# Attention stage rescheduled: the order of scores, exponentials, weight transposes, value products and the first output projection across the tensor, scalar and vector engines

A Trainium2 kernel in raw Bass, reviewed for correctness before it was run.

## The reference

~~~python
import numpy as np
import jax
import jax.numpy as jnp
def _softmax(x, axis=-1):
    return jax.nn.softmax(x, axis=axis)
def _gelu(x):
    return jax.nn.gelu(x, approximate=True)
def _silu(x):
    return jax.nn.silu(x)
def _sigmoid(x):
    return jax.nn.sigmoid(x)
def _layernorm(x, axis=-1, eps=1e-05):
    m = jnp.mean(x, axis=axis, keepdims=True)
    v = jnp.var(x, axis=axis, keepdims=True)
    return (x - m) / jnp.sqrt(v + eps)
def _scatter_add(tgt, idx, src, axis=0):
    return tgt.at[idx].add(src)
def _segment_sum(src, seg, n):
    return jax.ops.segment_sum(src, seg, n)
kernel_name = 'mk_perceiver_d1_seqx_r2_4997ce'
def setup_inputs(seed: int=0):
    np.random.seed(seed)
    _w = jnp.asarray
    def _rec_inputs():
        import jax
        import jax.numpy as jnp
        _rk = jax.random.key(seed)
        x = -0.0003929 + 0.9999 * jax.random.normal(jax.random.fold_in(_rk, 1), (1, 256, 512), jnp.float32)
        _lenS = 256 - jax.random.randint(jax.random.fold_in(_rk, 7), (1,), 0, max(1, 256 // 4) + 1, jnp.int32)
        _lenS2 = 25088 - jax.random.randint(jax.random.fold_in(_rk, 8), (1,), 0, max(1, 25088 // 4) + 1, jnp.int32)
        _ctx_1024P = jax.random.normal(jax.random.fold_in(_rk, 11), (1, 16, 512), jnp.float32)
        _ctx_1024c = jax.random.dirichlet(jax.random.fold_in(_rk, 511), 0.3 * jnp.ones((16,), jnp.float32), (1, 25088))
        _ctx_1024t = jnp.einsum('bsk,bkd->bsd', _ctx_1024c, _ctx_1024P)
        _ctx_1024t = _ctx_1024t * jax.lax.rsqrt(jnp.mean(jnp.square(_ctx_1024t)) + 1e-12) * 0.953939
        ctx_1024 = 2.81802e-05 + 1.00001 * (_ctx_1024t + 0.3 * jax.random.normal(jax.random.fold_in(_rk, 611), (1, 25088, 512), jnp.float32))
        return (x, ctx_1024)
    x, ctx_1024 = _rec_inputs()
    def _L0_xattn_setup():
        import jax, jax.numpy as jnp
        import numpy as np
        DIM = 512
        SCALE_DIM = 4
        QK_DIM = DIM // SCALE_DIM
        B, S = (4, 2048)
        key = jax.random.key(seed)
        ks = jax.random.split(key, 8)
        std = 1.0 / np.sqrt(DIM)
        return {'q': jax.random.normal(ks[0], (B, S, DIM), jnp.float32), 'k': jax.random.normal(ks[1], (B, S, DIM), jnp.float32), 'v': jax.random.normal(ks[2], (B, S, DIM), jnp.float32), 'Wq': jax.random.normal(ks[3], (QK_DIM, DIM), jnp.float32) * std, 'bq': jnp.zeros((QK_DIM,), jnp.float32), 'Wk': jax.random.normal(ks[4], (QK_DIM, DIM), jnp.float32) * std, 'bk': jnp.zeros((QK_DIM,), jnp.float32), 'Wv': jax.random.normal(ks[5], (DIM, DIM), jnp.float32) * std, 'bv': jnp.zeros((DIM,), jnp.float32)}
    _L0_xattn_all = _L0_xattn_setup()
    _L0_xattn_in = {k: v for k, v in _L0_xattn_all.items() if k in ('Wq', 'bq', 'Wk', 'bk', 'Wv', 'bv')}
    del _L0_xattn_all
    def _L0_attn_setup():
        import jax, jax.numpy as jnp
        import numpy as np
        import math
        D_MODEL, D_C, D_R, NH = (512, 128, 32, 16)
        HD = D_MODEL // NH
        B, T = (2, 1024)
        def _rope_tables(T, d_R):
            inv_freq = 1.0 / 10000.0 ** (jnp.arange(0, d_R, 2, dtype=jnp.float32) / d_R)
            t = jnp.arange(T, dtype=jnp.float32)
            freqs = jnp.outer(t, inv_freq)
            return (jnp.cos(freqs), jnp.sin(freqs))
        def _rotary_apply(x, cos, sin):
            d = x.shape[-1]
            x1, x2 = (x[..., :d // 2], x[..., d // 2:])
            return jnp.concatenate([x1 * cos - x2 * sin, x2 * cos + x1 * sin], axis=-1)
        key = jax.random.key(seed)
        ks = jax.random.split(key, 8)
        s = lambda fan_in: 1.0 / math.sqrt(fan_in)
        return {'x': jax.random.normal(ks[0], (B, T, D_MODEL), jnp.float32), 'W_kv_down': jax.random.normal(ks[1], (D_MODEL, D_C), jnp.float32) * s(D_MODEL), 'W_k_up': jax.random.normal(ks[2], (D_C, D_MODEL), jnp.float32) * s(D_C), 'W_v_up': jax.random.normal(ks[3], (D_C, D_MODEL), jnp.float32) * s(D_C), 'W_q': jax.random.normal(ks[4], (D_MODEL, D_MODEL), jnp.float32) * s(D_MODEL), 'W_q_rope': jax.random.normal(ks[5], (D_MODEL, D_R), jnp.float32) * s(D_MODEL), 'W_k_rope': jax.random.normal(ks[6], (D_C, D_R), jnp.float32) * s(D_C), 'W_o': jax.random.normal(ks[7], (D_MODEL, D_MODEL), jnp.float32) * s(D_MODEL)}
    _L0_attn_all = _L0_attn_setup()
    _L0_attn_in = {k: v for k, v in _L0_attn_all.items() if k in ('W_kv_down', 'W_k_up', 'W_v_up', 'W_q', 'W_q_rope', 'W_k_rope', 'W_o')}
    del _L0_attn_all
    def _L0_ffn_setup():
        import jax, jax.numpy as jnp
        import numpy as np
        B, S, H, E, D = (4, 2048, 512, 8, 128)
        key = jax.random.key(seed)
        k0, k1, k2, k3, k4 = jax.random.split(key, 5)
        scale_h = 1.0 / np.sqrt(H)
        scale_d = 1.0 / np.sqrt(D)
        return {'x': jax.random.normal(k0, (B, S, H), dtype=jnp.float32), 'gate_w': jax.random.normal(k1, (E, H), dtype=jnp.float32) * scale_h, 'wg': jax.random.normal(k2, (E, H, D), dtype=jnp.float32) * scale_h, 'wu': jax.random.normal(k3, (E, H, D), dtype=jnp.float32) * scale_h, 'wd': jax.random.normal(k4, (E, D, H), dtype=jnp.float32) * scale_d}
    _L0_ffn_all = _L0_ffn_setup()
    _L0_ffn_in = {k: v for k, v in _L0_ffn_all.items() if k in ('gate_w', 'wg', 'wu', 'wd')}
    del _L0_ffn_all
    return {'x': x, 'ctx_1024': ctx_1024, 'L0_xattn_Wq': _L0_xattn_in['Wq'], 'L0_xattn_bq': _L0_xattn_in['bq'], 'L0_xattn_Wk': _L0_xattn_in['Wk'], 'L0_xattn_bk': _L0_xattn_in['bk'], 'L0_xattn_Wv': _L0_xattn_in['Wv'], 'L0_xattn_bv': _L0_xattn_in['bv'], 'L0_attn_W_kv_down': _L0_attn_in['W_kv_down'], 'L0_attn_W_k_up': _L0_attn_in['W_k_up'], 'L0_attn_W_v_up': _L0_attn_in['W_v_up'], 'L0_attn_W_q': _L0_attn_in['W_q'], 'L0_attn_W_q_rope': _L0_attn_in['W_q_rope'], 'L0_attn_W_k_rope': _L0_attn_in['W_k_rope'], 'L0_attn_W_o': _L0_attn_in['W_o'], 'L0_ffn_gate_w': _L0_ffn_in['gate_w'], 'L0_ffn_wg': _L0_ffn_in['wg'], 'L0_ffn_wu': _L0_ffn_in['wu'], 'L0_ffn_wd': _L0_ffn_in['wd']}
def reference(x, ctx_1024, L0_xattn_Wq, L0_xattn_bq, L0_xattn_Wk, L0_xattn_bk, L0_xattn_Wv, L0_xattn_bv, L0_attn_W_kv_down, L0_attn_W_k_up, L0_attn_W_v_up, L0_attn_W_q, L0_attn_W_q_rope, L0_attn_W_k_rope, L0_attn_W_o, L0_ffn_gate_w, L0_ffn_wg, L0_ffn_wu, L0_ffn_wd):
    import jax
    import jax.numpy as jnp
    def _L0_xattn_ref(q, k, v, Wq, bq, Wk, bk, Wv, bv):
        import jax, jax.numpy as jnp
        import numpy as np
        DIM = 512
        SCALE_DIM = 4
        QK_DIM = DIM // SCALE_DIM
        B, S = (4, 2048)
        scale = jnp.asarray(np.sqrt(QK_DIM), q.dtype)
        qp = jnp.einsum('bsd,ed->bse', q, Wq) + bq
        kp = jnp.einsum('bsd,ed->bse', k, Wk) + bk
        vp = jnp.einsum('bsd,ed->bse', v, Wv) + bv
        z = jnp.einsum('bqe,bke->bqk', qp, kp)
        z = jax.nn.sigmoid(z / scale)
        return jnp.einsum('bqk,bkd->bqd', z, vp)
    def _L0_attn_ref(x, W_kv_down, W_k_up, W_v_up, W_q, W_q_rope, W_k_rope, W_o):
        import jax, jax.numpy as jnp
        import numpy as np
        import math
        D_MODEL, D_C, D_R, NH = (512, 128, 32, 16)
        HD = D_MODEL // NH
        B, T = (2, 1024)
        def _rope_tables(T, d_R):
            inv_freq = 1.0 / 10000.0 ** (jnp.arange(0, d_R, 2, dtype=jnp.float32) / d_R)
            t = jnp.arange(T, dtype=jnp.float32)
            freqs = jnp.outer(t, inv_freq)
            return (jnp.cos(freqs), jnp.sin(freqs))
        def _rotary_apply(x, cos, sin):
            d = x.shape[-1]
            x1, x2 = (x[..., :d // 2], x[..., d // 2:])
            return jnp.concatenate([x1 * cos - x2 * sin, x2 * cos + x1 * sin], axis=-1)
        Bb, Tt, _ = x.shape
        cos, sin = _rope_tables(Tt, D_R)
        cos = cos[None]
        sin = sin[None]
        c_kv = x @ W_kv_down
        k_rope = _rotary_apply(c_kv @ W_k_rope, cos, sin)
        k = (c_kv @ W_k_up).reshape(Bb, Tt, NH, HD)
        v = (c_kv @ W_v_up).reshape(Bb, Tt, NH, HD)
        q = (x @ W_q).reshape(Bb, Tt, NH, HD)
        q_rope = _rotary_apply(x @ W_q_rope, cos, sin)
        scale = math.sqrt(HD + D_R)
        scores = jnp.einsum('bqhd,bkhd->bhqk', q, k)
        scores = scores + jnp.einsum('bqr,bkr->bqk', q_rope, k_rope)[:, None]
        scores = scores / scale
        causal = jnp.triu(jnp.ones((Tt, Tt), dtype=bool), k=1)
        scores = jnp.where(causal[None, None], -jnp.inf, scores)
        w = jax.nn.softmax(scores, axis=-1)
        attn = jnp.einsum('bhqk,bkhd->bqhd', w, v).reshape(Bb, Tt, D_MODEL)
        return attn @ W_o
    def _L0_ffn_ref(x, gate_w, wg, wu, wd):
        import jax, jax.numpy as jnp
        import numpy as np
        B, S, H, E, D = (4, 2048, 512, 8, 128)
        b, s, h = x.shape
        xf = x.reshape(-1, h)
        logits = jnp.einsum('th,eh->te', xf, gate_w)
        expert_idx = jnp.argmax(logits, axis=-1)
        onehot = jax.nn.one_hot(expert_idx, gate_w.shape[0], dtype=x.dtype)
        g = jnp.einsum('th,ehd->etd', xf, wg)
        u = jnp.einsum('th,ehd->etd', xf, wu)
        inter = jnp.square(jax.nn.relu(g)) * u
        inter = inter * onehot.T[:, :, None]
        out = jnp.einsum('etd,edh->th', inter, wd)
        return out.reshape(b, s, h)
    x = x + _L0_xattn_ref(_layernorm(x, axis=-1), ctx_1024, ctx_1024, L0_xattn_Wq, L0_xattn_bq, L0_xattn_Wk, L0_xattn_bk, L0_xattn_Wv, L0_xattn_bv)
    x = x + _L0_attn_ref(_layernorm(x, axis=-1), L0_attn_W_kv_down, L0_attn_W_k_up, L0_attn_W_v_up, L0_attn_W_q, L0_attn_W_q_rope, L0_attn_W_k_rope, L0_attn_W_o)
    x = x + _L0_ffn_ref(_layernorm(x, axis=-1), L0_ffn_gate_w, L0_ffn_wg, L0_ffn_wu, L0_ffn_wd)
    return x
_drawn_inputs = setup_inputs
def setup_inputs(seed=0):
    import zlib
    import numpy as np
    out = dict(_drawn_inputs(seed))
    spreads = {'L0_xattn_bq': (0.0, 0.385), 'L0_xattn_bk': (0.0, 0.1), 'L0_xattn_bv': (0.0, 0.1)}
    factors = {'L0_attn_W_kv_down': 8.0,
     'L0_attn_W_k_up': 8.0,
     'L0_attn_W_v_up': 8.0,
     'L0_attn_W_q': 8.0,
     'L0_attn_W_q_rope': 8.0,
     'L0_attn_W_k_rope': 8.0,
     'L0_attn_W_o': 8.0,
     'L0_ffn_gate_w': 8.0,
     'L0_ffn_wg': 8.0,
     'L0_ffn_wu': 8.0,
     'L0_ffn_wd': 8.0}
    for name, (base, spread) in spreads.items():
        noise = np.random.default_rng([zlib.crc32(name.encode()), seed]).standard_normal(out[name].shape)
        drawn = base * np.exp(spread * noise) if base else spread * noise
        out[name] = jnp.asarray(drawn.astype(out[name].dtype))
    for name, factor in factors.items():
        out[name] = (out[name] * factor).astype(out[name].dtype)
    return out
~~~

## The kernel before

This version passed the check below.

Parts that the change does not touch are left out, as marked.

~~~python
from contextlib import ExitStack
import concourse.bass as bass
from concourse import mybir
ALU = mybir.AluOpType
ACT = mybir.ActivationFunctionType
F32 = mybir.dt.float32
F32R = mybir.dt.float32r
BF16 = mybir.dt.bfloat16
U32 = mybir.dt.uint32
AX_X = mybir.AxisListType.X
P = 128
T = 256
D = 512
TILE = 2048
EPS = 1e-5
SC = 1.0 / float(P) ** 0.5
HALF = (slice(0, TILE // 2), slice(TILE // 2, TILE))
UNITS = [(0, list(range(8))), (1, list(range(4))), (0, list(range(8, 16)))] + \
    [(1, list(range(4 * k, 4 * k + 4))) for k in range(1, 4)]
NU = len(UNITS)
class Steps:
    def __init__(self, sem, names, inc=1):
# ... lines 23 to 33 left out
def half(r):
    return slice(r * P, r * P + P)
def flat(t):
    return t.rearrange("p a b -> p (a b)")
def signals(nc, ctx, NB):
    def steps(name, names, inc=1):
        return Steps(ctx.enter_context(nc.semaphore("s_" + name)), names, inc)
    s = Named()
    tiles, last = range(NB), NB - 1
    halves = [(b, k) for b in tiles for k in range(2)]
    pairs = [(p, u) for p in range(NU) for u in range(2)]
    s.dx = [steps(f"dx{r}", ["x"], 16) for r in range(2)]
    s.dwk, s.did, s.dbk, s.dwq, s.dwq2, s.dwo = (steps(n, ["w"], 16) for n in ("dwk", "did", "dbk", "dwq", "dwq2", "dwo"))
    s.dt = [steps(f"dt{k}", [b for b in tiles if b != 1], 16) for k in range(2)]
    s.dtb = [steps(f"dt{k}b", [1], 16) for k in range(2)]
    s.dn0 = steps("dn0", tiles, 16)
    s.dn1 = steps("dn1", [b for b in tiles if b != 1], 16)
    s.dn1b = steps("dn1b", [1], 16)
    s.dlate = steps("dlate", range(10), 16)
    s.dup = steps("dup", range(10), 16)
    s.dwd = [steps(f"dwd{k}", [k, k + 2], 16) for k in range(2)]
    s.dout = steps("dout", range(3), 16)
    s.wz = steps("wz", ["wz"])
    s.pz = steps("pz", ["zacc", "one"])
    s.eps = steps("eps", ["eps"])
    s.sq0 = steps("sq0", ["sq"])
    s.wkh, s.wkl = steps("wkh", ["w"]), steps("wkl", ["w"])
    s.ln = steps("ln", [(n, "first", r) for r in range(2) for n in ("stats", "aggr")] + ["eps", "rec", "mul", "add", "inv"] +
                 [(n, m) for m in range(4) for n in ("stats", "aggr", "eps", "rec", "add", "inv")])
    s.lnq = steps("lnq", ["first", 0, 1, 2, 3])
    s.lnh = steps("lnh", [("first", 0), ("first", 1), 0, 1, 2, 3])
    s.lnt = steps("lnt", [("first", 0), ("first", 1), 0, (1, 0), (1, 1), (1, 2), (1, 3), 2, 3])
    s.lne_a = steps("lne_a", ["first", 1, 2, 3])
    s.lne_v = steps("lne_v", ["first", 0, 1])
    s.th, s.tl, s.nh, s.nl = (steps(n, halves) for n in ("th", "tl", "nh", "nl"))
    s.kw = steps("kw", range(2))
    s.kl = steps("kl", ["kl"])
    s.kp, s.kph, s.kpl = (steps(n, tiles) for n in ("kp", "kph", "kpl"))
    s.qp, s.qph, s.qpl = (steps(n, ["q"]) for n in ("qp", "qph", "qpl"))
    s.s, s.zf = steps("s", halves), steps("zf", halves)
    s.zh, s.zl, s.za = (steps(n, tiles) for n in ("zh", "zl", "za"))
    s.av, s.avh = (steps(n, range(NB - 2)) for n in ("av", "avh"))
    s.uph, s.upl = (steps(n, range(10)) for n in ("uph", "upl"))
    s.wqh, s.wql, s.woh, s.wol = (steps(n, range(2)) for n in ("wqh", "wql", "woh", "wol"))
    s.zs, s.zs1, s.zr = (steps(n, ["z"]) for n in ("zs", "zs1", "zr"))
    s.xb = steps("xb", range(2))
    s.av0, s.av1 = steps("av0", ["y"]), steps("av1", ["y"])
    s.ya = steps("ya", [0, (1, 0), (1, 1)])
    s.yt, s.yt_e, s.yt_l = (steps(n, [0, (1, 0), (1, 1)]) for n in ("yt", "yt_e", "yt_l"))
    s.xp = steps("xp", range(2))
    s.x1 = steps("x1", range(4))
    s.cs = steps("cs", range(2))
    s.hqh, s.hql, s.ck, s.ckv, s.qr, s.kr, s.k, s.v, s.ve = (
        steps(n, range(2)) for n in ("hqh", "hql", "ck", "ckv", "qr", "kr", "k", "v", "ve"))
    s.ka = steps("ka", [(0, 0), (0, 1), (0, 2), (0, 3), (1, 0), (1, 1), (1, 2), (1, 3)])
    s.rt = steps("rt", [(r, k) for r in range(2) for k in range(3)])
    s.ro = steps("ro", [(r, u) for r in range(2) for u in range(2)])
    s.q = steps("q", range(4))
    s.qaa = steps("qaa", [(t, i) for t in range(4) for i in (0, 2)])
    s.qav = steps("qav", [(t, i) for t in range(4) for i in (1, 3)])
    s.ss, s.mx, s.tr = (steps(n, pairs) for n in ("ss", "mx", "tr"))
    s.ex = steps("ex", [(p, u, c) for p, u in pairs for c in range(4 // (UNITS[p][0] + 1))])
    s.wta = steps("wta", [(0, 0), (2, 0), (3, 0), (4, 0), (5, 0), (5, 1)])
    s.wtv = steps("wtv", [(0, 1), (1, 0), (1, 1), (2, 1), (3, 1), (4, 1)])
    s.pv = steps("pv", range(NU))
    s.rc = steps("rc", [("inv", 0), ("wide", 0), ("inv", 1), ("wide", 1)])
    s.rr, s.rrs, s.ah, s.ae, s.al, s.wo = (steps(n, range(2)) for n in ("rr", "rr_s", "ah", "ae", "al", "wo"))
    s.lneh, s.lnel, s.lg = (steps(n, range(2)) for n in ("lne_h", "lne_l", "lg"))
    s.gt = steps("gt", [(n, r) for r in range(2) for n in ("copy", "max", "index", "float", "hot", "wide")])
    rk = [(0, 0), (0, 1), (1, 0), (1, 1)]
    s.gu = steps("gu", [(r, k, j) for r, k in rk for j in range(2)])
    s.gm, s.g2, s.it, s.fold = (steps(n, rk) for n in ("gm", "g2", "it", "fold"))
    s.pair = steps("pair", rk)
    s.four = steps("four", range(2))
    s.ti, s.tx, s.tih, s.til, s.om = (steps(n, range(2)) for n in ("ti", "tx", "tih", "til", "om"))
    s.ith, s.itl = (steps(n, [(r, g) for r in range(2) for g in range(4)]) for n in ("ith", "itl"))
    s.wdh, s.wdl = (steps(n, range(4)) for n in ("wdh", "wdl"))
    s.wd = steps("wd", [0, (1, "wide"), (1, 0), (1, 1)])
    s.x2 = steps("x2", ["x"])
    s.o = steps("o", range(3))
    return s
def program(nc, x, ctxn, ctxt, wkt, wqt, wvt, bqk, bv, kvd, kup, vup, wq, qrope, krope, wo, gate, wg, wu, wd,
            cossin, ident, mask, iota, out):
    NB = ctxn.shape[0] // D
    last = NB - 1
    with ExitStack() as ctx:
        s = signals(nc, ctx, NB)
        def sb(name, shape, dt=F32):
            return ctx.enter_context(nc.sbuf_tensor(name, shape, dt))
        def several(name, n, shape, dt=F32):
            with ExitStack() as group:
                return [group.enter_context(nc.sbuf_tensor(f"{name}{i}", shape, dt)) for i in range(n)]
        def once(name, shape, dt=F32):
            with nc.sbuf_tensor(name, shape, dt) as t:
                return t
        ps = [ctx.enter_context(nc.psum_tensor(f"ps{i}", [P, 1024], F32)) for i in range(4)]
        def bank(i):
            return ps[i // 2][:, 512 * (i % 2):512 * (i % 2) + 512]
        bqk_s = sb("bqk_s", [P, 2])
        st = sb("st", [P, 64])
        sq = sb("sq", [1, 8])
        zcol = sb("zcol", [P, 2])
        one_s = sb("one_s", [P, 1])
        eps_s = sb("eps_s", [P, 1])
        gate_s = sb("gate_s", [P, 4, 8])
        io_s = sb("io_s", [P, 8])
        sm_s = sb("sm_s", [P, 12, 8])
        lg = sb("lg", [P, 2, 8])
        mx = sb("mx", [P, 2, 8])
        ix = sb("ix", [P, 2, 8], U32)
        ixf = sb("ixf", [P, 2])
        oh = sb("oh", [P, 2, 8])
        sb("fill", [P, 40])
        id_s = sb("id_s", [P, P])
        x_s = sb("x_s", [P, 2, D])
        h_s = sb("h_s", [P, 2, D])
        yTh = once("yTh", [P, 4, T], F32R)
        hT = sb("hT", [P, 4, T])
        yTl = once("yTl", [P, 4, T], F32R)
        eexp, rr = (t[:] for t in several("er", 2, [P, D]))
        eexp = eexp.rearrange("p (h o) -> p h o", o=32)
        zacc = sb("zacc", [P, 1024])
        wz = once("wz", [P, 512], BF16)
        zsum = sb("zsum", [P, T])
        w_s = several("w", 4, [P, 512])
        hot = several("hot", 2, [P, 8, P])
        wvh = sb("wvh", [P, 4, D], F32R)
# ... lines 161 to 173 left out
        def sm(name, shape, dt=F32):
            return stream.enter_context(nc.sbuf_tensor(name, shape, dt))
# ... lines 176 to 198 left out
        wo_s = once("wo_s", [P, 4, D])
        wol = sb("wol", [P, 4, D], F32R)
        woh = sb("woh", [P, 4, D], F32R)
        wds = [sb(f"wds{i}", [P, 1024]) for i in range(2)]
# ... lines 203 to 209 left out
        def sa(name, shape, dt=F32):
            return att.enter_context(nc.sbuf_tensor(name, shape, dt))
# ... lines 212 to 216 left out
        rt = rtx.enter_context(nc.sbuf_tensor("rt", [32, 3, 2, T], F32))
        cs2 = rtx.enter_context(nc.sbuf_tensor("cs2", [64, 2, T], F32))
# ... lines 219 to 248 left out
        SB, TB = ((4, 6), (5, 7)), (0, 3)
        UB, IB = ((5, 7), (4, 0)), (6, 3)
        IC = (bank(3)[:, 0:P], bank(2)[:, 0:P])
        SIDES = ((2, slice(0, T)), (5, slice(T, D)))
# ... lines 253 to 271 left out
        def sbank(p, u):
            return bank(SB[p % 2][u])
        def weights_t(p, u):
            return (s.wta if (p, u) in s.wta.value else s.wtv).of((p, u))
        block = ctx.enter_context(nc.Block())
        @block.sync
# ... lines 278 to 346 left out
        def _(e):
# ... lines 348 to 428 left out
            def output_weights(k):
                n = slice(2 * k, 2 * k + 2)
                copy(flat(woh[:, n]), flat(wo_s[:, n])).then_inc(*s.woh.mark(k))
            def root(m):
                e.wait_ge(*s.ln.of(("aggr", m)))
                e.activation(col(m, 14), col(m, 9), ACT.Sqrt, bias=eps_s[:]).then_inc(*s.lnq.mark(m))
# ... lines 435 to 446 left out
                e.wait_ge(*s.q.of(t))
                for i in (0, 2):
                    copy(qa[64 * (i % 2):64 * (i % 2) + 32, 2 * t + i // 2, :],
                         bank(bk)[32 * i:32 * i + 32, 0:T]).then_inc(*s.qaa.mark((t, i)))
            table(ACT.Sqrt)
            e.wait_ge(*s.av0.of("y"))
            copy(y_s[:, 0, :], bank(4)).then_inc(*s.ya.mark(0))
            sum_turned(0, 0, slice(0, 4), 6)
            e.wait_ge(*s.dwo.of("w"))
            output_weights(0)
            root(0)
            e.wait_ge(*s.av1.of("y"))
            for w, cols in enumerate((slice(0, T), slice(T, D))):
                copy(y_s[:, 1, cols], bank(5)[:, cols]).then_inc(*s.ya.mark((1, w)))
            for w in range(2):
                sum_turned((1, w), 1, slice(2 * w, 2 * w + 2), (7, 4)[w])
            output_weights(1)
            e.wait_ge(*s.dlate.of(9))
            for w, f in enumerate((-0.125, 1.0)):
                copy(cs2[:, w, :], cs_s[:], f).then_inc(*s.cs.mark(w))
            e.wait_ge(*s.lne_v.of(0))
            copy(hqh[:, :, half(0)], hT[:, :, half(0)]).then_inc(*s.hqh.mark(0))
            latent(0, 1)
            root(1)
            e.wait_ge(*s.lnt.of((1, 3)))
            copy(hT[:, 2:4, half(1)], chunks(7)[:, 2:4], 2.0).then_inc(*s.lne_a.mark(1))
            e.wait_ge(*s.lne_v.of(1))
            e.wait_ge(*s.lne_a.of(1))
            copy(hqh[:, :, half(1)], hT[:, :, half(1)]).then_inc(*s.hqh.mark(1))
            e.wait_ge(*s.k.of(0))
            key_copies(0, 4, range(1))
            latent(1, 5)
            key_copies(0, 4, range(1, 4))
            value_copy(0, 6)
            table(ACT.Exp)
            e.wait_ge(*s.k.of(1))
            key_copies(1, 3, range(2))
            query_copies(0, 1)
            query_copies(1, 5)
            key_copies(1, 3, range(2, 4))
            value_copy(1, 0)
            def exps(p):
                qt, heads = UNITS[p]
                n, cs = P * (qt + 1), 4 // (qt + 1)
                for u in range(2):
                    w, k = w_s[2 * (p % 2) + u], 2 * p + u
                    e.wait_ge(*s.mx.of((p, u)))
                    if p >= 2:
                        e.wait_ge(*s.tr.of((p - 2, u)))
                    for c in range(cs):
                        h = heads[u + 2 * c]
                        e.activation(w[:, n * c:n * c + n], sbank(p, u)[:, n * c:n * c + n], ACT.Exp,
                                     bias=sm_s[:, k, 4 + c:5 + c], scale=-1.0,
                                     accum_out=esum[:, qt, h:h + 1]).then_inc(*s.ex.mark((p, u, c)))
            def weights_out(p, u):
                e.wait_ge(*s.tr.of((p, u)))
                if p >= 2:
                    e.wait_ge(*s.pv.of(p - 2))
                copy(wT[2 * (p % 2) + u][:], bank(TB[u])).then_inc(*s.wta.mark((p, u)))
            query_copies(2, 2)
            exps(0)
            query_copies(3, 1)
            weights_out(0, 0)
            exps(1)
            exps(2)
            weights_out(2, 0)
            exps(3)
            weights_out(3, 0)
            exps(4)
            e.wait_ge(*s.rr.of(0))
            copy(rr, bank(0)).then_inc(*s.rrs.mark(0))
            weights_out(4, 0)
            exps(5)
            table(ACT.Sqrt)
            weights_out(5, 0)
            weights_out(5, 1)
            root(2)
            e.wait_ge(*s.rr.of(1))
            e.wait_ge(*s.ae.of(0))
            copy(rr, bank(4)).then_inc(*s.rrs.mark(1))
            def norm_high(r, bk):
                e.wait_ge(*s.lnt.of(2 + r))
                copy(hTh[:, :, half(r)], chunks(bk), 2.0).then_inc(*s.lneh.mark(r))
            def norm_full(r, bk):
                e.wait_ge(*s.lnel.of(r))
                copy(hT[:, :, half(r)], chunks(bk), 2.0).then_inc(*s.lne_a.mark(2 + r))
            def down_high(k):
                e.wait_ge(*s.dwd[k % 2].of(k))
                copy(flat(wdh[:, 2 * k:2 * k + 2]), wds[k % 2][:]).then_inc(*s.wdh.mark(k))
            def square(r, k):
                e.wait_ge(*s.gu.of((r, k, 0)))
                e.wait_ge(*s.gt.of(("hot", r)))
                for i in range(4):
                    x_ = 4 * k + i
                    m = e.activation(gm[k][:, half(i)], bank(UB[k][0])[:, half(i)], ACT.Relu, scale=oh[:, r, x_:x_ + 1])
                m.then_inc(*s.gm.mark((r, k)))
                e.wait_ge(*s.gm.of((r, k)))
                if r:
                    e.wait_ge(*s.it.of((r - 1, k)))
                e.activation(g2[k][:], gm[k][:], ACT.Square).then_inc(*s.g2.mark((r, k)))
            def turned(r):
                e.wait_ge(*s.ti.of(r))
                copy(tih[r][:], bank(IB[r])[:, 0:P]).then_inc(*s.tih.mark(r))
            norm_high(0, 6)
            norm_full(0, 6)
            root(3)
            e.wait_ge(*s.wo.of(1))
            down_high(0)
            down_high(1)
            square(0, 0)
            norm_high(1, 2)
            norm_full(1, 2)
            square(0, 1)
            down_high(2)
            down_high(3)
            square(1, 0)
            turned(0)
            square(1, 1)
            turned(1)
        @block.vector
        def _(e):
            def split_t(b, k):
                n = HALF[k]
                e.wait_ge(*t_landed(b, k).of(b))
                e.wait_ge(*s.th.of((b, k)))
                if b == 1:
                    e.wait_ge(*(s.kl.of("kl") if k == 0 else s.kp.of(0)))
                e.tensor_tensor(tl[:, n], raw_t(b)[:, n], th[:, n], ALU.subtract).then_inc(*s.tl.mark((b, k)))
            def split_n(b, k):
                e.wait_ge(*n_landed(b, k).of(b))
                e.wait_ge(*s.nh.of((b, k)))
                if k == 0 and b >= 2:
                    e.wait_ge(*s.av.of(b - 2))
                if k == 1 and 1 <= b < last:
                    e.wait_ge(*s.avh.of(b - 1))
                if (b, k) == (last, 1):
                    e.wait_ge(*s.kp.of(last))
                e.tensor_tensor(n_part(nl, tl, b, k), raw_n(b, k), n_part(nh, th, b, k),
                                ALU.subtract).then_inc(*s.nl.mark((b, k)))
# ... lines 586 to 668 left out
            def output_weights(k):
                n = slice(2 * k, 2 * k + 2)
                e.wait_ge(*s.woh.of(k))
                e.tensor_tensor(flat(wol[:, n]), flat(wo_s[:, n]), flat(woh[:, n]), ALU.subtract).then_inc(*s.wol.mark(k))
            def norm_stats(m, bk):
                r = m % 2
# ... lines 675 to 698 left out
                n = half(r)
                e.wait_ge(*s.kr.of(r))
                if r == 0:
                    e.wait_ge(*s.cs.of(1))
                for k in range(2):
                    a = bank(bk)[32 * k:32 * k + 32, 0:T].rearrange("p (w n) -> p w n", w=2)
                    e.tensor_tensor(rt[:, k, :, n], a, cs2[32 * k:32 * k + 32, :, n],
                                    ALU.mult).then_inc(*s.rt.mark((r, k)))
                e.wait_ge(*s.rt.of((r, 1)))
                e.tensor_tensor(rt[:, 2, :, n], rt[:, 0, :, n], rt[:, 1, :, n], ALU.add).then_inc(*s.rt.mark((r, 2)))
            def spread(r, u):
                n = half(r)
                if u == 0:
                    e.wait_ge(*s.rt.of((r, 2)))
                d = qk[64 * u + 32:64 * u + 64, :, n].rearrange("p (w s) n -> p w s n", w=2)
                a = rt[:, 2, :, n].rearrange("p w (o n) -> p w o n", o=1).to_broadcast([32, 2, 8, P])
                e.tensor_copy(d, a).then_inc(*s.ro.mark((r, u)))
            def query_copies(t, bk):
                e.wait_ge(*s.q.of(t))
                for i in (1, 3):
                    e.tensor_copy(qa[64 * (i % 2):64 * (i % 2) + 32, 2 * t + i // 2, :],
                                  bank(bk)[32 * i:32 * i + 32, 0:T]).then_inc(*s.qav.mark((t, i)))
            sum_turned(0)
            e.wait_ge(*s.zs1.of("z"))
            e.tensor_copy(zcol[:], bank(0)[:, 0:2]).then_inc(*s.zr.mark("z"))
            e.wait_ge(*s.zr.of("z"))
            e.wait_ge(*s.dlate.of(9))
            for r in range(2):
                e.scalar_tensor_tensor(out=x_s[:, r, :], in0=bv_s[:], scalar=zcol[:, r:r + 1], in1=x_s[:, r, :],
                                       op0=ALU.mult, op1=ALU.add).then_inc(*s.xb.mark(r))
            output_weights(0)
            e.wait_ge(*s.xp.of(0))
            e.wait_ge(*s.xb.of(1))
            norm_stats(0, 2)
            norm_rows(0)
            sum_turned(1)
            e.wait_ge(*s.lnt.of(0))
            e.tensor_scalar(hT[:, :, half(0)], chunks(0), 2.0, None, ALU.mult).then_inc(*s.lne_v.mark(0))
            output_weights(1)
            query_low(0)
            e.wait_ge(*s.xp.of(1))
            norm_stats(1, 3)
            norm_rows(1)
            e.wait_ge(*s.lnt.of((1, 1)))
            e.tensor_scalar(hT[:, 0:2, half(1)], chunks(0)[:, 0:2], 2.0, None, ALU.mult).then_inc(*s.lne_v.mark(1))
            rope(0, 2)
            query_low(1)
            spread(0, 0)
            spread(0, 1)
            rope(1, 7)
            spread(1, 0)
            query_copies(0, 1)
            query_copies(1, 5)
            spread(1, 1)
            def maxima(p):
                c = 4 // (UNITS[p][0] + 1)
                for u in range(2):
                    e.wait_ge(*s.ss.of((p, u)))
                    e.tensor_reduce(sm_s[:, 2 * p + u, 4:4 + c], sbank(p, u).rearrange("p (c n) -> p c n", c=c),
                                    AX_X, ALU.min).then_inc(*s.mx.mark((p, u)))
            def weights_out(p, u):
                e.wait_ge(*s.tr.of((p, u)))
                if p in (2, 3):
                    e.wait_ge(*s.pv.of(p - 2))
                e.tensor_copy(wT[2 * (p % 2) + u][:], bank(TB[u])).then_inc(*s.wtv.mark((p, u)))
            def sums(qt):
                p = max(p for p in range(NU) if UNITS[p][0] == qt)
                e.wait_ge(*s.ex.of((p, 1, 3 if qt == 0 else 1)))
                e.reciprocal(einv[:, qt, :], esum[:, qt, :]).then_inc(*s.rc.mark(("inv", qt)))
                e.wait_ge(*s.rc.of(("inv", qt)))
                e.tensor_copy(eexp, einv[:, qt, :].rearrange("p (h o) -> p h o", o=1).to_broadcast([P, 16, 32])
                              ).then_inc(*s.rc.mark(("wide", qt)))
            src = [bank(1 + qt).rearrange("p (t n) -> p t n", t=4) for qt in range(2)]
            r4 = rr[:].rearrange("p (t n) -> p t n", t=4)
            def out_high(qt):
                e.wait_ge(*s.rrs.of(qt))
                e.wait_ge(*s.pv.of(2 if qt == 0 else 5))
                e.tensor_tensor(aTh[:, :, half(qt)], src[qt], r4, ALU.mult).then_inc(*s.ah.mark(qt))
            def out_low(qt):
                n = half(qt)
                e.tensor_tensor(aT[:, :, n], src[qt], r4, ALU.mult).then_inc(*s.ae.mark(qt))
                e.wait_ge(*s.ae.of(qt))
                e.tensor_tensor(aTl[:, :, n], aT[:, :, n], aTh[:, :, n], ALU.subtract).then_inc(*s.al.mark(qt))
            maxima(0)
            query_copies(2, 2)
            query_copies(3, 1)
            maxima(1)
            weights_out(0, 1)
            maxima(2)
            weights_out(1, 0)
            weights_out(1, 1)
            maxima(3)
            weights_out(2, 1)
            sums(0)
            maxima(4)
            weights_out(3, 1)
            out_high(0)
            maxima(5)
            out_low(0)
            weights_out(4, 1)
            sums(1)
            e.wait_ge(*s.wo.of(0))
            norm_stats(2, 6)
            norm_rows(2)
            out_high(1)
            out_low(1)
            def norm_low(r, bk):
                n = half(r)
                e.wait_ge(*s.lneh.of(r))
                e.scalar_tensor_tensor(out=hTl[:, :, n], in0=chunks(bk), scalar=2.0, in1=hTh[:, :, n],
                                       op0=ALU.mult, op1=ALU.subtract).then_inc(*s.lnel.mark(r))
            def down_low(k):
                n = slice(2 * k, 2 * k + 2)
                e.wait_ge(*s.wdh.of(k))
                e.tensor_tensor(flat(wdl[:, n]), wds[k % 2][:], flat(wdh[:, n]), ALU.subtract).then_inc(*s.wdl.mark(k))
            def route(r, bk):
                e.wait_ge(*s.lg.of(r))
                e.tensor_copy(lg[:, r, :], bank(bk)[:, 0:8]).then_inc(*s.gt.mark(("copy", r)))
                e.wait_ge(*s.gt.of(("copy", r)))
                e.max(mx[:, r, :], lg[:, r, :]).then_inc(*s.gt.mark(("max", r)))
                e.wait_ge(*s.gt.of(("max", r)))
                e.max_index(ix[:, r, :], mx[:, r, :], lg[:, r, :]).then_inc(*s.gt.mark(("index", r)))
                e.wait_ge(*s.gt.of(("index", r)))
                e.tensor_copy(ixf[:, r:r + 1], ix[:, r, 0:1]).then_inc(*s.gt.mark(("float", r)))
                e.wait_ge(*s.gt.of(("float", r)))
                e.tensor_scalar(oh[:, r, :], io_s[:], ixf[:, r:r + 1], None, ALU.is_equal).then_inc(*s.gt.mark(("hot", r)))
                e.tensor_copy(ixw[r][:], ixf[:, r:r + 1].to_broadcast([P, P])).then_inc(*s.gt.mark(("wide", r)))
            def inter(r, k):
                e.wait_ge(*s.g2.of((r, k)))
                e.wait_ge(*s.gu.of((r, k, 1)))
                if r:
                    e.wait_ge(*s.fold.of((r - 1, k)))
                e.tensor_tensor(flat(it[:, 4 * k:4 * k + 4]), bank(UB[k][1]), g2[k][:], ALU.mult).then_inc(*s.it.mark((r, k)))
            def fold(r, k):
                e.wait_ge(*s.it.of((r, k)))
                e.tensor_tensor(itp[:], it[:, 4 * k:4 * k + 2, :], it[:, 4 * k + 2:4 * k + 4, :], ALU.add
                                ).then_inc(*s.pair.mark((r, k)))
                e.wait_ge(*s.pair.of((r, k)))
                if k == 0:
                    e.tensor_tensor(itc[r][:], itp[:, 0, :], itp[:, 1, :], ALU.add).then_inc(*s.fold.mark((r, k)))
                else:
                    e.tensor_tensor(itn[:], itp[:, 0, :], itp[:, 1, :], ALU.add).then_inc(*s.four.mark(r))
                    e.wait_ge(*s.four.of(r))
                    e.wait_ge(*s.fold.of((r, 0)))
                    e.tensor_tensor(itc[r][:], itc[r][:], itn[:], ALU.add).then_inc(*s.fold.mark((r, k)))
            def hot_turned(r):
                e.wait_ge(*s.tx.of(r))
                a = IC[r].rearrange("p (o n) -> p o n", o=1).to_broadcast([P, 8, P])
                n = io_s[:].rearrange("p (e o) -> p e o", o=1).to_broadcast([P, 8, P])
                e.tensor_tensor(hot[r][:], a, n, ALU.is_equal).then_inc(*s.om.mark(r))
            def turned(r):
                e.wait_ge(*s.tih.of(r))
                e.tensor_tensor(til[r][:], bank(IB[r])[:, 0:P], tih[r][:], ALU.subtract).then_inc(*s.til.mark(r))
            def dealt(r, g):
                w = slice(2 * g, 2 * g + 2)
                if g == 0:
                    e.wait_ge(*s.om.of(r))
                    e.wait_ge(*s.til.of(r))
                for o, a, step in ((ith, tih, s.ith), (itl, til, s.itl)):
                    a = a[r][:].rearrange("p (o n) -> p o n", o=1).to_broadcast([P, 2, P])
                    e.tensor_tensor(o[r][:, w, :], hot[r][:, w, :], a, ALU.mult).then_inc(*step.mark((r, g)))
            def result(i, r, step, b, cols):
# ... lines 861 to 896 left out
        def _(e):
            def mm(o, w, x, start, stop):
                return e.matmul(o, w, x, start=start, stop=stop)
            KEYS = [(wkh, th), (wkl, th), (wkh, tl)]
# ... lines 901 to 1119 left out
            query(1, 5)
            e.wait_ge(*s.rt.of((0, 2)))
            query(2, 2)
            def head_scores(p):
                qt, heads = UNITS[p]
                n = P * (qt + 1)
                for i, h in enumerate(heads):
                    u, k = h % 2, i // 2
                    rows = slice(64 * u, 64 * u + 64)
                    mm(sbank(p, u)[:, n * k:n * k + n], qa[rows, h // 2, half(qt)], ka[rows, h // 2, 0:n],
                       i < 2, False)
                c = 512 // n
                for u in range(2):
                    o = sbank(p, u).rearrange("p (c n) -> p c n", c=c)[:, :, n - P:n]
                    mm(o, mk_s[:, 1, :], mk_s[:, 0:1, :].to_broadcast([P, c, P]), False, True).then_inc(*s.ss.mark((p, u)))
            def weights_turn(p):
                for u in range(2):
                    e.wait_ge(*s.ex.of((p, u, 4 // (UNITS[p][0] + 1) - 1)))
                    if p:
                        e.wait_ge(*weights_t(p - 1, u))
                    for c in range(4):
                        m = e.transpose(bank(TB[u])[:, c * P:c * P + P], w_s[2 * (p % 2) + u][:, c * P:c * P + P], id_s[:])
                    m.then_inc(*s.tr.mark((p, u)))
            def head_values(p):
                qt, heads = UNITS[p]
                for kt in range(qt + 1):
                    for i, h in enumerate(heads):
                        u, t, d = h % 2, h // 4, 32 * (h % 4)
                        c = (i // 2) * (qt + 1) + kt
                        m = mm(bank(1 + qt)[d:d + 32, t * P:t * P + P], v_s[:, kt, 32 * h:32 * h + 32],
                               wT[2 * (p % 2) + u][:, c * P:c * P + P], (t, kt) == (0, 0), (t, kt) == (3, qt))
                m.then_inc(*s.pv.mark(p))
            def sums_spread(qt, bk):
                e.wait_ge(*s.rc.of(("wide", qt)))
                for t in range(4):
                    m = e.transpose(bank(bk)[:, P * t:P * t + P], eexp[:, 4 * t:4 * t + 4, :].rearrange("p h o -> p (h o)"),
                                    id_s[:])
                m.then_inc(*s.rr.mark(qt))
            def project_o(r, bk):
                n = half(r)
                e.wait_ge(*s.ah.of(r))
                for i, (t, w) in enumerate(((aTh, woh), (aTh, wol), (aTl, woh))):
                    if i == 2:
                        e.wait_ge(*s.al.of(r))
                    for c in range(4):
                        m = mm(bank(bk), t[:, c, n], w[:, c, :], (i, c) == (0, 0), (i, c) == (2, 3))
                m.then_inc(*s.wo.mark(r))
            e.wait_ge(*s.qaa.of((1, 2)))
            e.wait_ge(*s.qav.of((1, 3)))
            e.wait_ge(*s.ro.of((0, 1)))
            e.wait_ge(*s.ka.of((0, 3)))
            e.wait_ge(*s.ve.of(0))
            head_scores(0)
            query(3, 1)
            e.wait_ge(*s.ro.of((1, 1)))
            e.wait_ge(*s.ka.of((1, 3)))
            head_scores(1)
            e.wait_ge(*s.ve.of(1))
            weights_turn(0)
            e.wait_ge(*s.qaa.of((3, 2)))
            e.wait_ge(*s.qav.of((3, 3)))
            head_scores(2)
            e.wait_ge(*weights_t(0, 0))
            e.wait_ge(*weights_t(0, 1))
            head_values(0)
            weights_turn(1)
            head_scores(3)
            weights_turn(2)
            head_values(1)
            head_scores(4)
            weights_turn(3)
            head_values(2)
            e.wait_ge(*weights_t(3, 0))
            sums_spread(0, 0)
            head_scores(5)
            e.wait_ge(*s.rrs.of(0))
            weights_turn(4)
            head_values(3)
            e.wait_ge(*s.wol.of(1))
            project_o(0, 6)
            weights_turn(5)
            head_values(4)
            sums_spread(1, 4)
            e.wait_ge(*weights_t(5, 1))
            head_values(5)
            def logits(r, bk):
                e.wait_ge(*s.lne_a.of(2 + r))
                for c in range(4):
                    m = mm(bank(bk)[:, 0:8], hT[:, c, half(r)], gate_s[:, c, :], c == 0, c == 3)
                m.then_inc(*s.lg.mark(r))
            def turn_index(r):
                e.wait_ge(*s.gt.of(("wide", r)))
                e.transpose(IC[r], ixw[r][:], id_s[:]).then_inc(*s.tx.mark(r))
            def turn(r):
                e.wait_ge(*s.fold.of((r, 1)))
                e.transpose(bank(IB[r])[:, 0:P], itc[r][:], id_s[:]).then_inc(*s.ti.mark(r))
            def experts_up(r, k, j):
                wh, wl = ((wgh, wgl), (wuh, wul))[j]
                n = 0
                for c in range(4):
                    for w, h in ((wh, hTh), (wl, hTh), (wh, hTl)):
                        n += 1
                        m = mm(bank(UB[k][j]), h[:, c, half(r)], flat(w[:, c, 4 * k:4 * k + 4, :]), n == 1, n == 12)
                m.then_inc(*s.gu.mark((r, k, j)))
            def down(r, o, experts, cols, wait_weights=False):
                for x_ in experts:
                    if cols.start == 0 and x_ % 2 == 0:
                        e.wait_ge(*s.ith.of((r, x_ // 2)))
                        e.wait_ge(*s.itl.of((r, x_ // 2)))
                    if wait_weights and x_ % 2 == 0:
                        e.wait_ge(*s.wdl.of(x_ // 2))
                    for j, (t, w) in enumerate(((ith, wdh), (ith, wdl), (itl, wdh))):
                        m = mm(o, t[r][:, x_, :], w[:, x_, cols], (x_, j) == (experts[0], 0) and not (r == 0 and x_),
                               (x_, j) == (experts[-1], 2) and not (r == 0 and x_ < 7))
                return m
            e.wait_ge(*s.lnh.of(2))
            e.wait_ge(*s.x1.of(2))
            transposes(h_s, 0, 6).then_inc(*s.lnt.mark(2))
            e.wait_ge(*s.ae.of(0))
            project_o(1, 1)
            e.wait_ge(*s.lnel.of(0))
            e.wait_ge(*s.upl.of(9))
            experts_up(0, 0, 0)
            experts_up(0, 0, 1)
            logits(0, 3)
            e.wait_ge(*s.lnh.of(3))
            e.wait_ge(*s.ae.of(1))
            transposes(h_s, 1, 2).then_inc(*s.lnt.mark(3))
            e.wait_ge(*s.rrs.of(1))
            experts_up(0, 1, 0)
            experts_up(0, 1, 1)
            e.wait_ge(*s.lnel.of(1))
            e.wait_ge(*s.x1.of(3))
            logits(1, 1)
            turn_index(0)
            e.wait_ge(*s.gm.of((0, 0)))
            experts_up(1, 0, 0)
            e.wait_ge(*s.it.of((0, 0)))
            experts_up(1, 0, 1)
            turn_index(1)
            turn(0)
            e.wait_ge(*s.gm.of((0, 1)))
            experts_up(1, 1, 0)
            experts_up(1, 1, 1)
            down(0, bank(1), range(4), slice(0, D), True)
# ... lines 1265 to 1269 left out
def kernel(**inputs):
# ... lines 1271 to 1289 left out
    arrays = {
# ... lines 1291 to 1312 left out
        "iota": c(np.tile(np.arange(8, dtype=np.float32), (P, 1))),
# ... lines 1314 to 1316 left out
    for name, a in arrays.items():
        feed[f"in_{name}"] = a
        args.append(nc.dram_tensor(f"in_{name}", a.shape, mybir.dt.from_np(a.dtype), kind="ExternalInput").ap())
    args.append(nc.dram_tensor("out_0", (1, T, D), F32, kind="ExternalOutput").ap())
# ... lines 1321 to 1324 left out
~~~

## The change

The change reorders the six attention units so that the tensor engine issues score products earlier and spends less time waiting for evacuated transposes. The first query tile finishes sooner: `head_values(2)` and `sums_spread(0, 0)` move forward, so `out_high(0)` and `project_o(0, 6)` can overlap the last units. The weight copies are redistributed between ScalarE and VectorE, and the name lists of `s.wta`, `s.wtv` and `s.pv` are rewritten to match the new issue order.

~~~diff
--- before.py
+++ after.py
@@ -92,11 +92,11 @@
     s.qaa = steps("qaa", [(t, i) for t in range(4) for i in (0, 2)])
     s.qav = steps("qav", [(t, i) for t in range(4) for i in (1, 3)])
     s.ss, s.mx, s.tr = (steps(n, pairs) for n in ("ss", "mx", "tr"))
     s.ex = steps("ex", [(p, u, c) for p, u in pairs for c in range(4 // (UNITS[p][0] + 1))])
-    s.wta = steps("wta", [(0, 0), (2, 0), (3, 0), (4, 0), (5, 0), (5, 1)])
-    s.wtv = steps("wtv", [(0, 1), (1, 0), (1, 1), (2, 1), (3, 1), (4, 1)])
-    s.pv = steps("pv", range(NU))
+    s.wta = steps("wta", [(2, 0), (3, 0), (4, 0), (4, 1), (5, 0), (5, 1)])
+    s.wtv = steps("wtv", [(0, 0), (0, 1), (1, 0), (1, 1), (2, 1), (3, 1)])
+    s.pv = steps("pv", [0, 2, 1, 3, 4, 5])
     s.rc = steps("rc", [("inv", 0), ("wide", 0), ("inv", 1), ("wide", 1)])
     s.rr, s.rrs, s.ah, s.ae, s.al, s.wo = (steps(n, range(2)) for n in ("rr", "rr_s", "ah", "ae", "al", "wo"))
     s.lneh, s.lnel, s.lg = (steps(n, range(2)) for n in ("lne_h", "lne_l", "lg"))
     s.gt = steps("gt", [(n, r) for r in range(2) for n in ("copy", "max", "index", "float", "hot", "wide")])
@@ -505,23 +505,23 @@
                 copy(wT[2 * (p % 2) + u][:], bank(TB[u])).then_inc(*s.wta.mark((p, u)))
             query_copies(2, 2)
             exps(0)
             query_copies(3, 1)
-            weights_out(0, 0)
             exps(1)
             exps(2)
             weights_out(2, 0)
             exps(3)
-            weights_out(3, 0)
-            exps(4)
             e.wait_ge(*s.rr.of(0))
             copy(rr, bank(0)).then_inc(*s.rrs.mark(0))
-            weights_out(4, 0)
+            exps(4)
+            weights_out(3, 0)
             exps(5)
             table(ACT.Sqrt)
+            weights_out(4, 0)
+            weights_out(4, 1)
+            root(2)
             weights_out(5, 0)
             weights_out(5, 1)
-            root(2)
             e.wait_ge(*s.rr.of(1))
             e.wait_ge(*s.ae.of(0))
             copy(rr, bank(4)).then_inc(*s.rrs.mark(1))
             def norm_high(r, bk):
@@ -757,9 +757,9 @@
                     e.tensor_reduce(sm_s[:, 2 * p + u, 4:4 + c], sbank(p, u).rearrange("p (c n) -> p c n", c=c),
                                     AX_X, ALU.min).then_inc(*s.mx.mark((p, u)))
             def weights_out(p, u):
                 e.wait_ge(*s.tr.of((p, u)))
-                if p in (2, 3):
+                if p >= 2:
                     e.wait_ge(*s.pv.of(p - 2))
                 e.tensor_copy(wT[2 * (p % 2) + u][:], bank(TB[u])).then_inc(*s.wtv.mark((p, u)))
             def sums(qt):
                 p = max(p for p in range(NU) if UNITS[p][0] == qt)
@@ -782,21 +782,21 @@
             maxima(0)
             query_copies(2, 2)
             query_copies(3, 1)
             maxima(1)
+            weights_out(0, 0)
             weights_out(0, 1)
             maxima(2)
             weights_out(1, 0)
             weights_out(1, 1)
             maxima(3)
+            sums(0)
             weights_out(2, 1)
-            sums(0)
             maxima(4)
-            weights_out(3, 1)
             out_high(0)
             maxima(5)
             out_low(0)
-            weights_out(4, 1)
+            weights_out(3, 1)
             sums(1)
             e.wait_ge(*s.wo.of(0))
             norm_stats(2, 6)
             norm_rows(2)
@@ -1178,29 +1178,27 @@
             weights_turn(0)
             e.wait_ge(*s.qaa.of((3, 2)))
             e.wait_ge(*s.qav.of((3, 3)))
             head_scores(2)
-            e.wait_ge(*weights_t(0, 0))
-            e.wait_ge(*weights_t(0, 1))
+            weights_turn(1)
             head_values(0)
-            weights_turn(1)
             head_scores(3)
             weights_turn(2)
+            head_scores(4)
+            e.wait_ge(*weights_t(2, 0))
+            sums_spread(0, 0)
+            e.wait_ge(*weights_t(2, 1))
+            head_values(2)
             head_values(1)
-            head_scores(4)
-            weights_turn(3)
-            head_values(2)
-            e.wait_ge(*weights_t(3, 0))
-            sums_spread(0, 0)
             head_scores(5)
             e.wait_ge(*s.rrs.of(0))
+            weights_turn(3)
+            project_o(0, 6)
             weights_turn(4)
             head_values(3)
-            e.wait_ge(*s.wol.of(1))
-            project_o(0, 6)
             weights_turn(5)
+            sums_spread(1, 4)
             head_values(4)
-            sums_spread(1, 4)
             e.wait_ge(*weights_t(5, 1))
             head_values(5)
             def logits(r, bk):
                 e.wait_ge(*s.lne_a.of(2 + r))
~~~

## The check

The check is the build for the chip, then a run in the instruction-level simulator with its race detector on. The run must end, and the outputs must be finite and agree with the reference within bounds. The ways it can end:

A. it passes
B. a data race: two accesses to the same memory (SBUF, PSUM or DRAM) that nothing orders, a PSUM bank conflict among them
C. a semaphore race: a wait that different increments can meet, or an increment or clear that is not ordered with a wait and can change what the wait sees
D. deadlock or hang: instructions wait on each other for ever, whether the build finds the cycle, the simulator stops, or the run times out
E. NaN or inf turns up in an output or on the way
F. wrong values: finite, but they differ from the reference by more than the check allows
G. a read of memory that was never written or still holds another tile's data, or an access out of bounds
H. the build refuses the kernel: no space, an operand or instruction that the hardware rules do not allow, or a check of the builder such as low-precision accumulation
I. the chip stops the program with an error

## The review, before the run

**Bank map.** `SB = ((4, 6), (5, 7))` puts the scores of even units in banks 4 and 6, and those of odd units in banks 5 and 7. `TB = (0, 3)` holds transposes. Values go to bank 1 (query tile 0) and bank 2 (query tile 1).

**Score banks, the main risk.** `head_scores` contains no wait. Before it overwrites unit p-2's scores, it depends on an earlier `weights_turn(p - 2)`, which waits on `s.ex`, the last read by ScalarE.
- `head_scores(2)` follows `weights_turn(0)`, `head_scores(3)` follows `weights_turn(1)`, and `head_scores(4)` follows `weights_turn(2)`. These are safe.
- `head_scores(5)` writes banks 5 and 7, which hold unit 3's scores. `weights_turn(3)` now comes after it, behind `e.wait_ge(*s.rrs.of(0))`.

The waits the tensor engine has passed by `head_scores(5)` are as follows.
- `ex` of unit 2.
- `weights_t(2, 0)`, which is `wta` = 1. ScalarE issues that copy before `exps(3)`.
- `rc` ("wide", 0). `sums(0)` waits for `ex((2, 1, 3))` only.
- `weights_t(2, 1)`, which is `wtv` = 5. VectorE reaches it after `maxima(3)`, and its waits are `tr((2, 1))` and `pv.of(0)`.

VectorE's read of unit 3 is therefore covered, but no wait follows `exps(3)`. ScalarE may still be reading banks 5 and 7 through `sbank(p, u)[:, n * c:n * c + n]` while the first `start=True` matmul overwrites them. The `rrs(0)` wait would give the order, since its copy follows `exps(3)` on ScalarE, but it stands one line too late.

**Bank 6 and the projection.** `project_o(0, 6)` now precedes `weights_turn(4)`. Bank 6 is `sbank(4, 1)`.
- The projection waits for `ah(0)` and later `al(0)`. These put it after `maxima(4)` and `maxima(5)` on VectorE, but not after `exps(4)` on ScalarE.
- ScalarE starts `exps(4)` right after the `rrs(0)` copy. `out_high(0)` and `weights_turn(3)` are released by that same `rrs(0)`.
- The u = 1 exponentials of unit 4 come third and fourth in `exps(4)`. At (172 + 256)/1.2, about 360 ns each, they run roughly 0.7 to 1.4 µs after the release.
- `out_high(0)` takes about (120 + 512)/0.96, or 660 ns, so an overlap in time is realistic.
- The Trainium skill's PSUM page says a TensorE write meeting a ScalarE read in one bank and quadrant is a collision. Even without an overlap, the order is undefined.

**Transpose banks: safe.** `weights_turn(p)` waits for `weights_t(p - 1, u)`. `sums_spread(0, 0)` takes bank 0 after `weights_t(2, 0)`, and `weights_turn(3)` takes it back after `rrs(0)`. `sums_spread(1, 4)` uses bank 4 after `weights_turn(4)` has waited for unit 4's `ex`.

**wT and w_s: safe.** `head_values(0)` is covered by `weights_turn(1)`'s waits on both copies, and `head_values(1)` by `weights_turn(2)`'s. Reuse of `wT` waits `pv.of(p - 2)`, now also on VectorE for every p >= 2. `exps` waits `tr((p - 2, u))` before rewriting `w_s`.

**Counts: consistent.** The tensor engine issues values in the order 0, 2, 1, 3, 4, 5, as `s.pv` lists, so `pv.of(2)` is 2 and `pv.of(1)` is 3. ScalarE's copies match `s.wta` and VectorE's match `s.wtv`, six each.

**Accumulation: safe.** Bank 1 receives units 0 then 2, and bank 2 receives 1, 3, 4, 5. The start flag is still on the first matmul per quadrant.

**Dropped `wol` wait: safe.** `output_weights(1)` precedes `out_high(0)` on VectorE, so `ah(0)` covers it.

**rr and eexp: safe.** `copy(rr, bank(4))` waits `ae(0)`. `sums(1)` rewrites `eexp` only after `rrs(0)`.

**Deadlock: none found.** `rr(0)` needs only units up to 3's maxima. `project_o(0, 6)` needs `maxima(5)`, whose scores are already issued. `root(2)` needs `wo(0)` and `ex((5, 1, 1))`, both reachable before `weights_out(5, 0)`.

No shapes, dtypes or allocations change. The least trusted place is `head_scores(5)` ahead of `weights_turn(3)`, followed by `project_o(0, 6)` ahead of `weights_turn(4)`.

Chances: A 4%, B 88%, C 2%, D 1%, E 0.5%, F 3%, G 0.5%, H 0.5%, I 0.5%.

Forecast: B.

## The result

The version failed with a data race.

~~~text
PsumBankConflict: PSUM bank conflict (core 0): PE WRITE(ps2) and the earlier Activation READ(ps2) both use PSUM bank 5, partitions 0-31, and nothing orders them: the earlier instruction is Activation instruction #473 and engine PE is only synchronized with Activation instructions through #471. Two engines may not access one 2048-byte PSUM bank within the same 32-partition quadrant at the same time, reads included and whether or not their bytes overlap (here partitions 0-127 on Activation and 0-127 on PE): the bank is one single-ported RAM per partition and the hardware does not arbitrate. On trn2 the NEFF runs to completion and NRT reports TRAINIUM_NC_ERROR_TYPE_PSUM_COLLISION (NRT_EXEC_COMPLETED_WITH_ERR, code 1004), a colliding read can return corrupted data and a colliding Activation or DVE write is mostly dropped; measured for every pairing of a PE write, an Activation read or write and a DVE read or write in one block, clean across quadrants and across banks. Order the two with a semaphore wait, or put them on different banks. (neuron-cc's scheduler fences such pairs, in a pass concourse does not run; Tile serializes the accesses to each PSUM bank.)
Prior Instruction I-1800 : ACT Activation out=[dt.float32@w2_set+256:[[512, 128], [1, 256]], dt.float32@esum_set+22:[[32, 128], [1, 1]]] in=[dt.float32@ps2_set+768:[[1024, 128], [1, 256]], dt.float32@sm_s_set+53:[[96, 128], [1, 1]], -1, 0] func=ActivationFunctionType.Exp  update:S[s_ex]++1
Current Instruction I-6568 :  PE Matmult out=[dt.float32@ps2_set+512:[[1024, 128], [1, 256]]] in=[dt.float32@qk_set+3584:[[4096, 64], [1, 256]], dt.float32@qk_set+1664:[[4096, 64], [1, 128]]] start_tensor_calc=True stop_tensor_calc=False tile_size=(64, 128) tile_position=(0, 0) 
~~~

## The repair

A later version passed the same check. Against the failing version:

~~~diff
--- before.py
+++ after.py
@@ -1183,21 +1183,24 @@
             head_values(0)
             head_scores(3)
             weights_turn(2)
             head_scores(4)
             e.wait_ge(*weights_t(2, 0))
             sums_spread(0, 0)
             e.wait_ge(*weights_t(2, 1))
             head_values(2)
             head_values(1)
+            e.wait_ge(*s.ex.of((3, 1, 1)))
             head_scores(5)
             e.wait_ge(*s.rrs.of(0))
             weights_turn(3)
+            e.wait_ge(*s.wol.of(1))
+            e.wait_ge(*s.ex.of((4, 1, 1)))
             project_o(0, 6)
             weights_turn(4)
             head_values(3)
             weights_turn(5)
             sums_spread(1, 4)
             head_values(4)
             e.wait_ge(*weights_t(5, 1))
             head_values(5)
             def logits(r, bk):
~~~

## Which parts matter

Each of these was run through the same check:

- only the part of the repair at lines 1192 to 1192 (from `head_scores(5)`) of the failing version: failed with a data race, as before
- only the part of the repair at lines 1195 to 1195 (from `project_o(0, 6)`) of the failing version: failed with a data race, as before

## Why

**The reported pair.** The current instruction writes `dt.float32@ps2_set+512`, 256 columns, with `start_tensor_calc=True`. `bank(5)` is columns 512 to 1023 of `ps2`, so this is the first matmul of `head_scores(5)`: u = 0, k = 0, bank `SB[1][0]` = 5.

The prior instruction is an `Exp` that reads `ps2_set+768`, which is column 256 of bank 5. Its accumulator is `esum_set+22` = 16 + 6, so query tile 1, head 6. Its bias is `sm_s_set+53` = 6·8 + 4 + 1, so k = 6 and c = 1. That is `exps(3)`, u = 0, c = 1. Unit 3 shares banks 5 and 7 with unit 5, because `SB[p % 2]` depends only on parity.

**Why nothing orders them.** `head_scores` has no wait of its own. In the version before, `weights_turn(3)` stood ahead of `head_scores(5)`, and its wait on `s.ex` for unit 3 held the tensor engine until ScalarE had read the scores. The change moves `weights_turn(3)` below `head_scores(5)`.

The last ScalarE event the tensor engine has waited for by then is `e.wait_ge(*weights_t(2, 0))`, a copy that ScalarE issues just before `exps(3)`. This fits "only synchronized with Activation instructions through #471" with the read at #473, though the text does not identify #471. VectorE's chain adds nothing later: `sums(0)` waits for `ex` of unit 2. `maxima(3)` covers VectorE's own read of the bank, not ScalarE's. The wait `e.wait_ge(*s.rrs.of(0))`, whose copy follows `exps(3)`, comes one line too late.

The two named accesses touch different columns, 256 to 511 against 0 to 255 of the bank. The check works per bank and quadrant. By the code, the c = 0 exponential, which reads the very columns being overwritten, is no better ordered.

**The second place.** `project_o(0, 6)` writes bank 6 = `SB[0][1]`, which holds the u = 1 scores of unit 4. It used to follow `weights_turn(4)`; now it precedes it. Its waits on `s.ah` and `s.al` trace back to `rrs(0)`, `maxima(4)` and `maxima(5)`. None of them follows `exps(4)` on ScalarE.

**The repair.**
- `e.wait_ge(*s.ex.of((3, 1, 1)))` before `head_scores(5)` waits for unit 3's last exponential, so it covers banks 5 and 7.
- `e.wait_ge(*s.ex.of((4, 1, 1)))` before `project_o(0, 6)` waits for unit 4's last exponential, so it covers bank 6.

Both are real waits on completion of the reading instructions, so they cure the fault and do not merely quiet the check. The runs show that both places are needed: each part alone still failed with a data race, and the two together passed.

`e.wait_ge(*s.wol.of(1))` restores a wait that the change had dropped. By the code it looks redundant: VectorE runs `output_weights(1)` long before `out_high(0)`, and `project_o` waits for `ah(0)`. No run separates it from the `ex` wait beside it.

**Not settled.** The messages of the two partial runs are not printed, so the bank 6 conflict as the second failure is read from the code. Moving the `rrs(0)` wait above `head_scores(5)` would, by program order on ScalarE, also cover unit 3's reads (not run).

## On a chip

It can do harm on a chip whenever the two accesses overlap in time. The Trainium skill's PSUM page states that a TensorE write meeting a ScalarE read in one bank and quadrant raises `PSUM_COLLISION` with status 1004 and mostly gives the reader wrong data; even without overlap, the code lets unit 5's scores replace unit 3's before they are exponentiated. Whether the timing on a chip brings the two together was not run.

## The review in hindsight

The review was right in letter and in place. The deciding step was to note that "`head_scores` contains no wait" and then to check, for each unit, which earlier `weights_turn(p - 2)` supplied the order. Three of the four cases need only a look; `head_scores(5)` is the one where the turn now comes afterwards. Listing the latest waits the tensor engine had passed, and separating VectorE's read of the bank from ScalarE's, closed the other routes.

It also named the second place, `project_o(0, 6)` ahead of `weights_turn(4)`, and the partial runs confirm that a repair at `head_scores(5)` alone is not enough.

One omission lies in the time estimate there. It uses the plain PSUM formula, about 360 ns per exponential, although `bias=sm_s[:, k, 4 + c:5 + c]` is a pointer operand, which adds about 93 ns to the instruction, though back-to-back activations overlap by about as much. The conclusion did not rest on it.

The review judged the dropped `wol` wait safe. The repair restores that wait, but no run shows that it was needed.

## What to carry to other kernels

When instructions are reordered in hand-synchronized code, ask of each moved block which later blocks relied on the waits inside it. Here `weights_turn` guarded the score banks for writers that carry no wait of their own on ScalarE's reads. For every PSUM bank that is reused, list all engines that read the previous contents and find a wait for each one, since a wait that covers VectorE's read need not cover ScalarE's. Check by bank and quadrant, not by columns, and look for a second site after finding the first: each half of this repair failed alone.
